# A change to a kernel

A Trainium2 kernel in raw Bass. Each change is traced through the code before it is run; then its result is given, and at the end why.

## The inputs

From the reference program:

~~~python
kernel_name = 'mk_vit_tower_cls_d2_tok_img1024_r4_274b4b'
~~~

The reference program's inputs, by name, type and shape:

~~~text
x: float32 [64, 3, 64, 64]
cls_tok: float32 [1, 1, 256]
L0_tok_W: float32 [768, 256]
L0_attn_Wr: float32 [256, 256]
L0_attn_Wk: float32 [256, 256]
L0_attn_Wv: float32 [256, 256]
L0_attn_Wo: float32 [256, 256]
L0_attn_r_mu: float32 [256]
L0_attn_k_mu: float32 [256]
L0_attn_v_mu: float32 [256]
L0_attn_w: float32 [256]
L0_attn_u: float32 [256]
L0_ffn_gate_w: float32 [1024, 256]
L0_ffn_up_w: float32 [1024, 256]
L0_ffn_down_w: float32 [256, 1024]
L0_ffn_s_in: float32 [1]
L0_ffn_s_in_down: float32 [1]
L1_attn_Wq: float32 [256, 1024]
L1_attn_Wk: float32 [256, 1024]
L1_attn_Wv: float32 [256, 1024]
L1_attn_Wo: float32 [1024, 256]
L1_attn_bo: float32 [256]
L1_ffn_gate_w: float32 [64, 256]
L1_ffn_gate_b: float32 [64]
L1_ffn_w1: float32 [64, 176, 256]
L1_ffn_w2: float32 [64, 256, 176]
L1_ffn_w3: float32 [64, 176, 256]
L1_ffn_ws1: float32 [352, 256]
L1_ffn_ws2: float32 [256, 352]
L1_ffn_ws3: float32 [352, 256]
~~~

## The kernel

This version passes the check below. Parts that the changes do not touch are left out, as marked.

~~~python
from contextlib import ExitStack
import concourse.bass as bass
from concourse import mybir
F32 = mybir.dt.float32
BF16 = mybir.dt.bfloat16
F32R = mybir.dt.float32r
I32 = mybir.dt.int32
U32 = mybir.dt.uint32
ALU = mybir.AluOpType
ACT = mybir.ActivationFunctionType
AX = mybir.AxisListType
RMAX = bass.bass_isa.ReduceOp.max
P = 128
B, T, D = 64, 17, 256
N = B * T
NT = -(-N // P)
DC = D // P
CH = 4
CW = N // CH
CB = B // CH
# ... lines 21 to 37 left out
E, TOPK, CAP = 64, 6, 128
EI = 176
EH = EI // 2
SI = 2 * EI
SIC = [(0, 128), (128, 256), (256, 352)]
SKIP = 8192
EB = 8
LATE = 4
SG = CAP // EB
XW = D + E + E // 2
# ... lines 48 to 54 left out
    return a.broadcast_to(shape)
def need(eng, semaphore, count):
    if not (isinstance(count, int) and count <= 0):
        eng.wait_ge(semaphore, count)
# ... lines 59 to 64 stand in the diff
    def restart(self, at=0):
        self.at = at
    def cut(self, shape, dt=F32):
        n = 1
# ... lines 69 to 81 left out
def build(nc, A, out):
    with ExitStack() as ctx:
        def sem(name):
            return ctx.enter_context(nc.semaphore(name))
# ... lines 86 to 89 left out
        ps = ctx.enter_context(nc.psum_tensor("ps", [P, 8, 512], F32))
# ... lines 91 to 93 left out
        ident = sb("ident", [P, P])
# ... lines 95 to 116 left out
        lay8 = sb("lay8_sb", [P, EB + SG + 1])
# ... lines 118 to 120 left out
        reg1 = Region(early.enter_context(nc.sbuf_tensor("region1", [P, R1W], F32)), R1W)
# ... lines 122 to 198 left out
        w2 = [reg1.cut([EH, 2, D]) for _ in range(4)]
# ... lines 200 to 215 left out
        group = reg2.cut([E, N], BF16)
# ... lines 217 to 219 left out
        code = reg2.cut([P, N])
        best8 = reg2.cut([P, EB])
        wide8 = reg2.cut([P, SG, EB])
        slotf = reg2.cut([P, E])
# ... lines 224 to 226 left out
        xb = [reg2.cut([P, XW]) for _ in range(EB)]
        assert reg2.at <= attn_at
        es = [reg2.cut([P, EI]) for _ in range(2)]
        eh = [reg2.cut([P, EI]) for _ in range(2)]
        xbT = [reg2.cut([P, DC, CAP]) for _ in range(2)]
# ... lines 232 to 259 left out
        spot_e = [nTh[:, 0, :], nTh[:, 1, :], nTl[:, 0, :], nTl[:, 1, :]]
        gate_l = cuts(at_word(R1 + gate_at, DC * E, "gate_low"), 0, [DC, E])
        w2_low = at_word(R1 + w2_at, 4 * 2 * D, "w2_low")
        w2_l = [cuts(w2_low, k * 2 * D, [2, D])[0:EH] for k in range(4)]
        ehT_h, ehT_l = ([cuts(pairs_low, (2 * u + k) * 2 * CAP, [2, CAP])[0:EH] for k in range(2)] for u in range(2))
# ... lines 265 to 268 left out
        w2_h = [cuts(high, k * 2 * D, [2, D])[0:EH] for k in range(2)]
# ... lines 270 to 350 left out
        s_w2 = sems("s_w2", 4)
# ... lines 352 to 360 left out
        s_hsh = sem("s_hsh")
        s_z = sem("s_z")
        s_h4 = sem("s_h4")
# ... lines 364 to 370 stand in the diff
        s_w2l = sem("s_w2l")
# ... lines 372 to 380 stand in the diff
        s_before = sem("s_before")
        s_group = sem("s_group")
        s_rep = sem("s_rep")
        s_val = sem("s_val")
        s_wide = sem("s_wide")
        s_tabps = sem("s_tabps")
        s_tab = sem("s_tab")
        s_slot = sem("s_slot")
        s_back = sems("s_back", NT)
        s_sum = sem("s_sum")
        s_late = sem("s_late")
# ... lines 392 to 394 left out
        def slot_of(table, e):
            return table[:, e:e + 1] if isinstance(e, int) else table[:, bass.ds(e, 1)]
# ... lines 397 to 399 left out
        def tiles(x, a, b):
            return x[:, a:b, :] if b < NT else x[0:rows(a), a, :]
        LN_PARTS = [(0, 6), (6, NT)]
# ... lines 403 to 408 stand in the diff
            return 4 + g % 4 if k == 2 else g % 2
        RKV = [(1, 0), (2, 0), (1, 1), (2, 1), (0, 0), (0, 1)]
        MIXED = {1: 2, 2: 4, 0: 6}
# ... lines 412 to 414 left out
        def _(sp):
# ... lines 416 to 449 left out
            sp.dma_start(lay8[:, :], A["lay8"]).then_inc(s_wo1, 16)
# ... lines 451 to 456 left out
            for e in range(4):
                sp.dma_start(w13[e], A["moe_w13"][e]).then_inc(s_w13[e], 16)
                sp.dma_start(w2[e], A["moe_w2"][e]).then_inc(s_w2[e], 16)
# ... lines 460 to 465 left out
                sp.dma_start(x_rows[t * P:t * P + rows(t), 0:D], xn[0:rows(t), t, :]).then_inc(s_xrow, 16)
            def load13(e, m):
                need(sp, s_eh13, e - 3)
# ... lines 469 to 475 stand in the diff
            sp.dma_start(x_rows[0:(NT - 1) * P, D:XW].rearrange("(t p) d -> p t d", p=P),
                         xpk[:, 0:NT - 1, :]).then_inc(s_xrow, 16)
            sp.dma_start(x_rows[(NT - 1) * P:N, D:XW], xpk[0:rows(NT - 1), NT - 1, :]).then_inc(s_xrow, 16)
# ... lines 479 to 484 left out
            for j in range(4):
                sp.wait_ge(s_add[j], 16 * (E - LATE) // 4)
# ... lines 487 to 495 left out
        def _(pool):
            nc.gpsimd.memset(ident[:, :], 0.0).then_inc(s_const, 1)
# ... lines 498 to 506 left out
            nc.gpsimd.affine_select(out=ident[:, :], in_=ident[:, :], compare_op=ALU.not_equal, fill=1.0, base=0,
# ... lines 508 to 510 left out
            nc.gpsimd.tensor_copy(ident_bf[:, :], ident[:, :]).then_inc(s_ident, 1)
# ... lines 512 to 556 left out
            nc.gpsimd.tensor_tensor(h[:, :, :], h[:, :, :], bc(bo, 1, NT), ALU.add).then_inc(s_hbo, 1)
# ... lines 558 to 568 left out
            for j in range(EB):
                nc.gpsimd.memset(xb[j], 0.0).then_inc(s_xbz, 1)
            pool.wait_ge(s_xbz, 9)
            nc.gpsimd.memset(first[:, :, 0:1], 0.0).then_inc(s_xbz, 1)
            nc.gpsimd.tensor_copy(spread_e, bc(ident[0:E, 0:E], 2, SG)).then_inc(s_xbz, 1)
            nc.gpsimd.iota(code, [[-1, N]], SKIP, 0, allow_small_or_imprecise_dtypes=True).then_inc(s_xbz, 1)
# ... lines 575 to 577 left out
            def gated_shared(k):
# ... lines 579 to 581 left out
                nc.gpsimd.tensor_tensor(hsh[0:m, ic, q * CW:(q + 1) * CW], shg[k % 3][0:m, :], shu[k % 3][0:m, :],
                                        ALU.mult).then_inc(s_hsh, 1)
            for k in range(9):
                gated_shared(k)
            pool.wait_ge(s_xrow, 16 * (NT + 2))
            pool.wait_ge(s_yzero, 16)
            last_token = pool.to_reg(N - 1)
            last_row = pool.to_reg(N * TOPK)
# ... lines 590 to 599 stand in the diff
            def put(e, m8):
                m = m8 % 4
                pool.wait_ge(s_yb, e + 1)
                pool.wait_ge(s_sld, e + 1)
                nc.gpsimd.indirect_dma_start(
# ... lines 605 to 614 stand in the diff
            for e in range(3, 5):
                gather(e, 0, e)
            gated_shared(10)
            gated_shared(11)
            run_steps(pool_step)
        @block.tensor
        def _(pe):
            def ln(k, lo=0, hi=len(groups)):
                pe.wait_ge(s_ident, 2)
                for g in range(lo, hi):
# ... lines 625 to 629 left out
                    for t in range(a, b):
                        for c in range(DC):
                            last = nc.tensor.transpose(
                                ps[:, ln_bank(k, g), c * 256 + (t - a) * P:c * 256 + (t - a) * P + rows(t)],
                                xn[0:rows(t), t, c * P:(c + 1) * P], ident[0:rows(t), 0:rows(t)])
                    last.then_inc(ln_tr[k], 1)
            def product(out, parts_a, parts_b, first, last):
                nc.tensor.matmul(out, parts_a[0], parts_b[0], start=first, stop=False)
                nc.tensor.matmul(out, parts_a[0], parts_b[1], start=False, stop=False)
                return nc.tensor.matmul(out, parts_a[1], parts_b[0], start=False, stop=last)
# ... lines 640 to 661 left out
            def transpose_weight(m):
                pe.wait_ge(s_wq, m + 1)
                for c in range(2):
# ... lines 665 to 667 left out
                    bank = ps[:, k % 2, :].bitcast(BF16)
                    for j in range(8):
                        src = wqb[m][:, j * D + c * P:j * D + (c + 1) * P] if m < 2 else \
# ... lines 671 to 711 left out
            def transpose_tokens(g):
                pe.wait_ge(s_xq, g + 1)
                pe.wait_ge(s_wT, 6 if g == 2 else 4)
                bank = ps[:, min(g, 1), :].bitcast(BF16)
# ... lines 716 to 730 left out
            def transpose_hidden(t):
# ... lines 732 to 734 left out
                bank = ps[:, 6, :].bitcast(BF16)
# ... lines 736 to 767 left out
            def attention(n, j):
# ... lines 769 to 773 left out
                if project:
# ... lines 775 to 797 left out
                    for g in range(4):
# ... lines 799 to 801 left out
                        for t in range(4):
                            mm = nc.tensor.transpose(
                                ps[:, b, t * P:(t + 1) * P],
                                vT[:, 16 * g + 4 * t:16 * g + 4 * t + 4, :].rearrange("p b t -> p (b t)"),
                                ident[:, :])
# ... lines 807 to 837 left out
            def shared(k):
                q, ic = k // 3, k % 3
                a, b = SIC[ic]
                for u in range(2):
                    n = 2 * k + u
                    bank = n % 4 if n < 6 else n % 2
                    if n >= 4:
                        pe.wait_ge(s_sh_ev, n - 3 if n < 6 else n - 1)
                    for c in range(DC):
                        cs = slice(q * CW, (q + 1) * CW)
# ... lines 848 to 861 stand in the diff
                    project(t, HP - 1, HP)
                else:
                    pe.wait_ge(s_h3, t - 3)
# ... lines 865 to 874 left out
            for q in range(CH):
# ... lines 876 to 880 left out
                cs = slice(q * CW, (q + 1) * CW)
                for c in range(DC):
                    mm = product(ps[0:E, 6 + q % 2, 0:CW], (gate_h[:, c, :], gate_l[:, c, :]),
                                 (nTh[:, c, cs], nTl[:, c, cs]), c == 0, c == 1)
                mm.then_inc(s_lq, 1)
            pe.wait_ge(s_lgT, CH)
            logits = ps[:, 4:6, :].rearrange("p a b -> p (a b)")
            nc.tensor.transpose(logits[:, (NT - 1) * E:NT * E], lgT[:, 0:P], ident[0:E, 0:E])
            for t in range(NT):
                mm = nc.tensor.transpose(logits[0:rows(t), t * E:(t + 1) * E], lgT[:, t * P:t * P + rows(t)], ident[0:E, 0:E])
            mm.then_inc(s_logit, 1)
            second_shared(0, 2)
            second_shared(1, 3)
# ... lines 894 to 905 left out
            second_shared(2, 4)
            second_shared(3, 2)
            shared(7)
            def spread_groups(bank, q, c):
# ... lines 910 to 947 stand in the diff
                    pe.wait_ge(s_xbT, n + 1)
                    pe.wait_ge(s_w13[m], 4 * (n - m) + 16)
                    need(pe, s_eh, n - 1)
                    for c in range(DC):
# ... lines 952 to 990 stand in the diff
            pe.wait_ge(s_late, LATE)
            pe.wait_ge(s_ehl, E)
            def late_sums(t, j, more):
                mm = None
                for u in range(2):
                    mm = nc.tensor.matmul(ps[0:rows(t), SUM_BANK[t], 0:D], spot_e[j][:, t * P:t * P + rows(t)],
                                          y_parts[j][:, u, :], start=(j == 0 and u == 0),
                                          stop=(j == LATE - 1 and u == 1 and not more))
                return mm
            def row_sums(t):
                pe.wait_ge(s_back[t], 16)
                for k in range(TOPK):
                    mm = nc.tensor.matmul(ps[0:rows(t), SUM_BANK[t], 0:D], ident[0:rows(t), 0:rows(t)],
                                          picked[t][0:rows(t), k * D:(k + 1) * D], start=False, stop=(k == TOPK - 1))
                mm.then_inc(s_sum, 1)
            for j in range(LATE - 1):
                pe.wait_ge(s_late, LATE + j + 1)
                for t in range(6):
                    late_sums(t, j, t in PE_TILES)
            pe.wait_ge(s_late, 2 * LATE)
            for t in range(6):
                late_sums(t, LATE - 1, t in PE_TILES).then_inc(s_sum, 1)
            for t in range(6, NT):
                if t == NT - 1:
                    pe.wait_ge(s_fin, 1)
                for j in range(LATE):
# ... lines 1017 to 1021 left out
        def _(act):
            def squares(k, lo, hi):
                for t in range(lo, hi):
                    r = slice(0, rows(t))
                    act.wait_ge((s_h0, s_h1, s_h2, s_h3)[k], t + 1)
                    nc.scalar.activation(xn[r, t, :], h[r, t, :], ACT.Square, scale=-float(D), bias=hsum[r, t:t + 1],
# ... lines 1028 to 1034 left out
            def ln(k, lo=0, hi=len(groups)):
                for g in range(lo, hi):
# ... lines 1037 to 1039 left out
                    nc.scalar.activation((nT if k < 2 else nTh)[:, :, a * P:a * P + w],
                                         ps[:, ln_bank(k, g), :].rearrange("p (c n) -> p c n", c=DC)[:, :, 0:w],
                                         ACT.Copy).then_inc(ln_nT[k], 1)
# ... lines 1043 to 1048 left out
            nc.scalar.activation(cls2[:, :], cls_raw[:, :], ACT.Copy).then_inc(s_cls, 1)
# ... lines 1050 to 1078 left out
            for s in (1, 2, 0):
                for c in range(DC):
                    nc.scalar.activation(mix[s][:, c, :].rearrange("p (b t) -> p b t", t=T)[:, :, 1:T],
                                         nT[:, c, :].rearrange("p (b t) -> p b t", t=T)[:, :, 0:T - 1],
                                         ACT.Copy, scale=omu[:, s, c:c + 1]).then_inc(s_shift, 1)
            def move_weight(m):
                for k in (2 * m, 2 * m + 1):
                    act.wait_ge(s_wtr, k + 1)
                    bank = ps[:, k % 2, :].bitcast(BF16)
                    if m < 2:
                        nc.scalar.activation(wT[m][:, k % 2, :], bank, ACT.Copy).then_inc(s_wT, 1)
                    else:
                        nc.scalar.activation(wT[2][:, :, (k % 2) * P:(k % 2 + 1) * P],
                                             bank.rearrange("p (j n) -> p j n", j=IC), ACT.Copy).then_inc(s_wT, 1)
            act.wait_ge(s_scanz, 1)
            n = 0
            for s, o in RKV:
                for q in range(CH):
                    act.wait_ge(s_rkv, n + 1)
                    src = ps[:, 2 + n % 6, 0:CW]
                    cs = slice(q * CW, (q + 1) * CW)
                    if s == 0:
                        nc.scalar.activation(sig[:, o, cs], src, ACT.Sigmoid).then_inc(s_rkv_ev, 1)
# ... lines 1102 to 1107 left out
                    else:
                        nc.scalar.activation(vv[:, o, cs], src, ACT.Copy).then_inc(s_rkv_ev, 1)
# ... lines 1110 to 1117 left out
            def move_tokens(g):
                act.wait_ge(s_xtr, g + 1)
                w = 2 * P + rows(3 * g + 2)
                nc.scalar.activation(xqT[:, :, g * 3 * P:g * 3 * P + w],
                                     ps[:, min(g, 1), :].bitcast(BF16)[:, 0:6 * P].rearrange(
                                         "p (c n) -> p c n", c=DC)[:, :, 0:w], ACT.Copy).then_inc(s_xqT, 1)
# ... lines 1124 to 1132 left out
            def high_part(n, j):
                act.wait_ge(s_wpair[j], 16 * (n // 2 + 1) if isinstance(n, int) else (n - j) * 8 + 16)
                nc.scalar.activation(wpair_h[j], wpair[j], ACT.Copy).then_inc(s_whi, 1)
# ... lines 1136 to 1139 left out
            for n in range(NT + 4):
                if n < NT:
# ... lines 1142 to 1145 left out
                    nc.scalar.activation(gate[n % 2][r, :], ps[r, 2:4, :].rearrange("p a b -> p (a b)"),
                                         ACT.Silu, scale=alp[r, 0:1]).then_inc(s_gate, 1)
# ... lines 1148 to 1153 left out
                if 0 <= n - 3 < NT:
# ... lines 1155 to 1158 left out
                    nc.scalar.activation(hqT[t % 2][:, :, 0:rows(t)],
                                         ps[:, 6, :].bitcast(BF16).rearrange("p (j n) -> p j n", j=IC)[:, :, 0:rows(t)],
                                         ACT.Copy).then_inc(s_hqT, 1)
# ... lines 1162 to 1174 left out
            def move(n, j):
                first = 0 if isinstance(n, int) and n == 0 else 4 * HPF * n - 8
                if not (isinstance(n, int) and n == HP):
                    for k in range(12):
# ... lines 1179 to 1184 left out
                        src = ps[:, q, 0:CW]
                        if k // 4 == 0:
                            nc.scalar.activation(qT[:, CB * q:CB * (q + 1), 0:T], src.rearrange("p (b t) -> p b t", t=T),
                                                 ACT.Copy, scale=0.125).then_inc(s_evac, 1)
# ... lines 1189 to 1194 left out
                        else:
                            nc.scalar.activation(vT[:, CB * q:CB * (q + 1), 0:T], src.rearrange("p (b t) -> p b t", t=T),
                                                 ACT.Copy).then_inc(s_evac, 1)
                    for g in range(4):
                        act.wait_ge(s_fill, first + 13 + g)
                        nc.scalar.activation(vp[j][:, 4 * g:4 * g + 4, :].rearrange("p a b -> p (a b)"), ps[:, g, :],
                                             ACT.Copy).then_inc(s_evac, 1)
                    first += 16
                if not (isinstance(n, int) and n == 0):
                    for g in range(8):
                        act.wait_ge(s_fill, first + 1 + g)
                        for hd in range(2):
# ... lines 1207 to 1210 left out
                            ins = nc.scalar.activation(
                                dst.rearrange("p (k w) -> p k w", k=2),
                                ps[f, g % 4, 0:4 * GW].rearrange("p (k h w) -> p k h w", k=2, h=2)[:, :, hd, :], ACT.Copy)
                        ins.then_inc(s_evac, 1)
            act.wait_ge(s_zero, 3)
            for n in range(HP + 1):
                if n == HP:
                    exponents(n - 1)
                    act.wait_ge(s_moew, 16 * 7)
                    for k in range(2):
                        nc.scalar.activation(shared_h[k], shared_w[k], ACT.Copy)
                    nc.scalar.activation(gate_h, gate_w, ACT.Copy).then_inc(s_whi, 1)
                move(n, n % 2)
            def shared_halves(k):
                m = SIC[k % 3][1] - SIC[k % 3][0]
                if k >= 3:
                    act.wait_ge(s_hsh, k - 2)
                for u, (dst, func) in enumerate(((shg, ACT.Silu), (shu, ACT.Copy))):
                    act.wait_ge(s_sh, 2 * k + u + 1)
                    bank = (2 * k + u) % 4 if k < 3 else u
                    nc.scalar.activation(dst[k % 3][0:m, :], ps[0:m, bank, 0:CW], func).then_inc(s_sh_ev, 1)
# ... lines 1232 to 1242 left out
            for q in range(CH):
                act.wait_ge(s_lq, q + 1)
                nc.scalar.activation(lgT[:, q * CW:(q + 1) * CW], ps[0:E, 6 + q % 2, 0:CW], ACT.Copy).then_inc(s_lgT, 1)
            nc.scalar.activation(gsum[:, 0:1], mhalf[:, 0:1], ACT.Exp)
            act.wait_ge(s_glg, 1)
            nc.scalar.activation(lg, lg, ACT.Exp).then_inc(s_gexp, 1)
            nc.scalar.activation(spare, mhalf[:, 0:1], ACT.Silu)
            for k in range(3, 3 * CH):
# ... lines 1251 to 1285 stand in the diff
            chain = [0]
            def link(ins):
                chain[0] += 1
# ... lines 1289 to 1291 left out
            def add_rows(t, bank, scale, done):
                r = slice(0, rows(t))
                V.scalar_tensor_tensor(out=h[r, t, :], in0=ps[r, bank, 0:D], scalar=scale, in1=h[r, t, :], op0=ALU.mult,
                                       op1=ALU.add, accum_out=hsum[r, t:t + 1]).then_inc(done, 1)
# ... lines 1296 to 1304 left out
            def ln_variance(k, part):
                a, b = LN_PARTS[part]
                dve.wait_ge(s_sq, NT * k + b)
                V.tensor_scalar(veps[:, a:b], hvar[:, a:b], float(D) ** -3, EPS, ALU.mult, ALU.add).then_inc(ln_pow, 1)
            def ln_finish(k, part):
# ... lines 1310 to 1313 left out
                link(V.tensor_scalar(nwt[:, a:b], nwt[:, a:b], -0.5, 1.5, ALU.mult, ALU.add))
# ... lines 1315 to 1317 left out
            def block_scales(am, sc, low, scb, g, twice=False):
                link(V.tensor_scalar(sc[0], am, gs6[:, g:g + 1], 448.0, ALU.mult, ALU.min))
                link(V.tensor_scalar(low, sc[0], 2.0 ** -6, None, ALU.max))
                link(V.scalar_tensor_tensor(out=sc[1], in0=low, scalar=E_MAGIC, in1=sc[0], op0=ALU.mult, op1=ALU.add))
                if twice:
                    link(V.scalar_tensor_tensor(out=scb.rearrange("p (b r) -> p b r", r=2), in0=bc(low, 2, 2), scalar=E_MAGIC,
                                                in1=bc(sc[1], 2, 2), op0=ALU.mult, op1=ALU.subtract))
# ... lines 1325 to 1383 left out
            V.scalar_tensor_tensor(out=cls2[:, :], in0=cls2[:, :].bitcast(F32), scalar=cls_row[:, 1:2], in1=cls_raw[:, :],
                                   op0=ALU.mult, op1=ALU.add).then_inc(s_clsb, 1)
# ... lines 1386 to 1413 left out
            for i, s in enumerate((1, 2, 0)):
                for c in range(DC):
                    dve.wait_ge(s_shift, 2 * i + c + 1)
                    V.scalar_tensor_tensor(out=mix[s][:, c, :], in0=nT[:, c, :], scalar=rvec[:, s, c:c + 1],
                                           in1=mix[s][:, c, :], op0=ALU.mult, op1=ALU.add).then_inc(s_mix, 1)
            dve.wait_ge(s_msk, 4)
            by_t = lambda a: a.rearrange("p (b t) -> p b t", t=T)
            def gated_state(o):
                dve.wait_ge(s_rkv_ev, (5 + o) * CH)
                V.tensor_tensor(vv[:, o, :], sA[o], sig[:, o, :], ALU.mult).then_inc(s_y0, 1)
            for o in range(DC):
                dve.wait_ge(s_d0, 7)
                dve.wait_ge(s_rkv_ev, (2 * o + 1) * CH)
# ... lines 1427 to 1429 left out
                dve.wait_ge(s_rkv_ev, (2 * o + 2) * CH)
# ... lines 1431 to 1487 left out
            def low_part(n, j):
                dve.wait_ge(s_whi, n + 1)
                V.tensor_tensor(wpair_l[j], wpair[j], wpair_h[j].bitcast(F32), ALU.subtract).then_inc(s_wlo, 1)
# ... lines 1491 to 1550 left out
            def low_parts(k, lo, hi):
                for g in range(lo, hi):
# ... lines 1553 to 1555 left out
                    V.tensor_tensor(nTl[:, :, a * P:a * P + w],
                                    ps[:, ln_bank(k, g), :].rearrange("p (c n) -> p c n", c=DC)[:, :, 0:w],
                                    nTh[:, :, a * P:a * P + w].bitcast(F32), ALU.subtract).then_inc(ln_low[k], 1)
            def softmax(n, j):
                for half in range(2):
                    dve.wait_ge(s_qk, 2 * n + half + 1)
                    for hd in range(2):
                        bias = alibi[:, 2 * n + hd, :] if isinstance(n, int) else \
                            alibi[:, bass.ds(2 * n + hd, 1), :].rearrange("p a b -> p (a b)")
                        for q in range(4):
                            r = slice(SLOT * q, SLOT * q + SLOT)
                            s0 = GT * hd + 8 * half
                            last = V.tensor_tensor(
# ... lines 1569 to 1572 left out
                    last.then_inc(s_ext, 1)
# ... lines 1574 to 1577 left out
                V.tensor_tensor(s, s, bc(smx, 2, T), ALU.subtract).then_inc(s_sub, 1)
                dve.wait_ge(s_exp, n + 1)
                V.tensor_reduce(ssum, s, AX.X, ALU.add).then_inc(s_att, 1)
# ... lines 1581 to 1585 left out
                need(dve, s_spread, 4 * n)
# ... lines 1587 to 1597 left out
            for k in range(2):
                V.tensor_tensor(shared_l[k], shared_w[k], shared_h[k].bitcast(F32), ALU.subtract)
            V.tensor_tensor(gate_l, gate_w, gate_h.bitcast(F32), ALU.subtract).then_inc(s_wlo, 1)
# ... lines 1601 to 1609 left out
                    low_parts(3, 0, 2)
            ln_variance(3, 1)
            low_parts(3, 2, 3)
            ln_finish(3, 1)
# ... lines 1614 to 1620 stand in the diff
            prob, nth16 = xpk[:, :, 0:E], xpk.bitcast(BF16)[:, :, 2 * E:3 * E]
            link(V.tensor_reduce(gmx, logits, AX.X, ALU.max))
            V.tensor_tensor(lg, logits, bc(gmx, 2, E), ALU.subtract).then_inc(s_glg, 1)
            shared_sum(0, 2)
            dve.wait_ge(s_gexp, 1)
            link(V.tensor_reduce(gsum, lg, AX.X, ALU.add))
            link(V.reciprocal(gsum, gsum))
            link(V.tensor_tensor(prob, lg, bc(gsum, 2, E), ALU.mult))
            link(V.tensor_tensor(rank, prob, bc(gate_b, 1, NT), ALU.add))
# ... lines 1630 to 1640 left out
            link(V.tensor_tensor_scan(nth.rearrange("p t e -> p (t e)"), first.rearrange("p t e -> p (t e)"),
                                      selb.rearrange("p t e -> p (t e)"), 0.0, ALU.mult, ALU.add))
            V.tensor_copy(nth16, nth).then_inc(s_xpk, 1)
            shared_sum(1, 3)
            dve.wait_ge(s_before, 1)
            link(V.tensor_scalar(group32, ps[0:E, 5:8, :].rearrange("p a b -> p (a b)")[:, 0:N], 256.0 - 0.4375, G_MAGIC,
                                 ALU.add, ALU.add))
            V.tensor_scalar(group, group32, G_MAGIC, None, ALU.subtract).then_inc(s_group, 1)
            def mask_groups(src, a, w):
                V.scalar_tensor_tensor(out=val[:, a:a + w], in0=src, scalar=lay8[:, EB + SG:EB + SG + 1], in1=code[:, a:a + w],
                                       op0=ALU.is_equal, op1=ALU.mult).then_inc(s_val, 1)
            def best_slots(q):
# ... lines 1653 to 1663 stand in the diff
                        dve.wait_ge(s_got[e % 4], 4 * (e - e % 4) + 16)
                dve.wait_ge(s_slot, q + 1)
                V.tensor_scalar(sloti[:, to:to + EB], slotf[:, at:at + EB], 0.0, None, ALU.add).then_inc(s_tab, 1)
            shared_sum(2, 4)
            dve.wait_ge(s_rep, 3)
            mask_groups(ps[:, 5:8, :].rearrange("p a b -> p (a b)")[:, 0:N], 0, N)
            best_slots(0)
            widen_slots(0)
            shared_sum(3, 2)
            keep_slots(0)
            shared_sum(4, 3)
            dve.wait_ge(s_rep, 6)
            mask_groups(ps[:, 5:8, :].rearrange("p a b -> p (a b)")[:, 0:N], 0, N)
            best_slots(1)
            widen_slots(1)
            shared_sum(5, 4)
# ... lines 1680 to 1703 stand in the diff
                    need(dve, s_add[m], 4 * (n - 8 - m) + 16)
                    dve.wait_ge(s_slot, b + 1)
                    V.scalar_tensor_tensor(out=sld[m8], in0=slot_of(slotf, n), scalar=float(TOPK),
                                           in1=slot_of(xb[m8].bitcast(BF16), 2 * (D + E) + n), op0=ALU.mult,
# ... lines 1708 to 1733 stand in the diff
                dve.wait_ge(s_back[t], 16)
                p = picked[t][r, :].rearrange("p (k d) -> p k d", k=TOPK)
                link(V.tensor_tensor(p[:, 0:3, :], p[:, 0:3, :], p[:, 3:6, :], ALU.add))
                link(V.tensor_tensor(p[:, 0, :], p[:, 0, :], p[:, 1, :], ALU.add))
                link(V.tensor_tensor(h[r, t, :], h[r, t, :], p[:, 2, :], ALU.add))
                link(V.tensor_tensor(h[r, t, :], h[r, t, :], p[:, 0, :], ALU.add))
            def add_sums(t):
                r = slice(0, rows(t))
                dve.wait_ge(s_sum, NT + 1 + PE_TILES.index(t) if t in PE_TILES else t + 1)
                V.tensor_tensor(h[r, t, :], ps[r, SUM_BANK[t], 0:D], h[r, t, :], ALU.add).then_inc(s_fin, 1)
# ... lines 1744 to 1758 left out
def kernel(**inputs):
# ... lines 1760 to 1792 left out
    lay |= {
# ... lines 1794 to 1799 left out
        "lay8": np.concatenate([np.repeat(np.eye(8), 16, 0), np.tile(np.eye(16), (8, 1)),
# ... lines 1801 to 1809 left out
~~~

## The check

Each version is built for the chip and then run in the instruction-level simulator with its race detector on. The run must end, and the outputs must be finite and agree with the reference within bounds. A version can fail by a data race, a semaphore race, a deadlock, NaN or inf, wrong values, a read of memory that it has not written, or a refusal by the build. The simulator fills memory that was never written with NaN and refuses most reads of bytes that still belong to an earlier tile. The race detector takes semaphore waits and drains, with what follows from them, as order. Queue order serves between TensorE's matmuls and transposes, except in the row-tile case below; on another engine it does not order a compute instruction's write after an earlier compute instruction's read, whatever the distance. It also counts as data races, when nothing orders them, two engines on one PSUM bank and 32-partition quadrant, reads included; two matmuls from different row tiles of one tiling mode into one bank and quadrant; and two Pool instructions in which different Q7 cores both read or both write the same 16 partitions, the cores being counted from each operand's start partition. A wait on an engine's compute instruction covers its earlier compute instructions. Most reads of SBUF or PSUM bytes last written under another tensor's name are refused, padding included.

## Change 1, to the kernel above

~~~diff
--- before.py
+++ after.py
@@ -59,6 +59,12 @@
 def run_steps(step):
     for n in range(-5, E + 3):
         step(n, n // EB, n % EB)
+def tokens_turned(e):
+    return e + 1
+def hidden_turned(e):
+    return e + 4
+def rows_made(e):
+    return e + 5
 class Region:
     def __init__(self, tile, words):
         self.tile, self.words, self.at = tile, words, 0
@@ -364,7 +370,7 @@
         s_sld = sem("s_sld")
         s_got = sems("s_got", 4)
         s_xbz = sem("s_xbz")
-        s_xtb = sem("s_xtb")
+        s_step = sem("s_step")
         s_xbT = sem("s_xbT")
         s_ehl = sem("s_ehl")
         s_w2h = sem("s_w2h")
@@ -372,9 +378,7 @@
         s_eh13 = sem("s_eh13")
         s_es = sem("s_es")
         s_eh = sem("s_eh")
-        s_ehtr = sem("s_ehtr")
         s_ehT = sem("s_ehT")
-        s_y = sem("s_y")
         s_yb = sem("s_yb")
         s_add = sems("s_add", 4)
         s_xpk = sem("s_xpk")
@@ -403,6 +407,7 @@
         SUM_BANK = [0, 1, 2, 3, 4, 6, 5, 7, 0]
         PE_TILES = (1, 3, 5)
         MIX_BANK = [2, 3, 4, 5, 6, 7, 0, 1, 2]
+        HT_BANK = (4, 1)
         def ln_bank(k, g):
             if k == 3:
                 return (0, 1, 5, 4, 5)[g]
@@ -469,7 +474,7 @@
                 sp.dma_start(w13[m], A["moe_w13"][e] if isinstance(e, int) else
                              A["moe_w13"][bass.ds(e, 1)].rearrange("e p c n -> p (e c) n")).then_inc(s_w13[m], 16)
             def load2(e, m):
-                need(sp, s_y, e - 3)
+                need(sp, s_w2l, 2 * (e - 3))
                 sp.dma_start(w2[m], A["moe_w2"][e] if isinstance(e, int) else
                              A["moe_w2"][bass.ds(e, 1)].rearrange("e p c n -> p (e c) n")).then_inc(s_w2[m], 16)
             sp.wait_ge(s_xpk, 1)
@@ -590,10 +595,10 @@
             def gather(e, b, m8):
                 m = m8 % 4
                 at = EB * (b % 2) + m8
-                pool.wait_ge(s_tab, b + 1)
-                need(pool, s_xtb, e - 7)
-                need(pool, s_sld, e - 7)
-                need(pool, s_got[m], 4 * (e - 4 - m) + 16)
+                if m8 == 0:
+                    pool.wait_ge(s_tab, b + 1)
+                if e < EB:
+                    need(pool, s_got[m], 4 * (e - 4 - m) + 16)
                 nc.gpsimd.indirect_dma_start(
                     out=xb[m8], out_offset=None, in_=x_rows, in_offset=bass.IndirectOffsetOnAxis(ap=sloti[:, at:at + 1], axis=0),
                     bounds_check=last_token, oob_is_err=False).then_inc(s_got[m], 16)
@@ -605,10 +610,10 @@
                     out=y_rows, out_offset=bass.IndirectOffsetOnAxis(ap=sld[m8], axis=0), in_=yb[m], in_offset=None,
                     bounds_check=last_row, oob_is_err=False).then_inc(s_add[m], 16)
             def pool_step(n, b, m8):
+                if 0 <= n - 3 < E - LATE:
+                    put(n - 3, (m8 - 3) % EB)
                 if 5 <= n + 5 < E:
                     gather(n + 5, b + (m8 + 5) // EB, (m8 + 5) % EB)
-                if 0 <= n - 3 < E - LATE:
-                    put(n - 3, (m8 - 3) % EB)
             for e in range(3):
                 gather(e, 0, e)
             gated_shared(9)
@@ -848,14 +853,16 @@
                         mm = product(ps[0:b - a, bank, 0:CW], (shared_h[u][:, c, a:b], shared_l[u][:, c, a:b]),
                                      (nTh[:, c, cs], nTl[:, c, cs]), c == 0, c == 1)
                     mm.then_inc(s_sh, 1)
-            def second_shared(t, bank):
-                pe.wait_ge(s_hsh, 3 * -(-min((t + 1) * P, N) // CW))
-                need(pe, s_h4, t - 2)
+            def shared_rows(t, bank):
                 for ic in range(3):
                     w = SIC[ic][1] - SIC[ic][0]
                     mm = nc.tensor.matmul(ps[0:rows(t), bank, 0:D], hsh[0:w, ic, t * P:t * P + rows(t)],
                                           shared_w2[0:w, ic, :], start=(ic == 0), stop=(ic == 2))
-                mm.then_inc(s_z, 1)
+                return mm
+            def second_shared(t, bank):
+                pe.wait_ge(s_hsh, 3 * -(-min((t + 1) * P, N) // CW))
+                need(pe, s_h4, t - 2)
+                shared_rows(t, bank).then_inc(s_z, 1)
             pe.wait_ge(s_evac, 4 * HPF * HP)
             for t in range(NT):
                 if t < 4:
@@ -910,38 +917,50 @@
                 a, w = c * 512, min(512, N - c * 512)
                 e0 = EB * q
                 src = spread_e[:, e0:e0 + EB, :] if isinstance(q, int) else spread_e[:, bass.ds(e0, EB), :]
-                nc.tensor.matmul(ps[:, bank, 0:w], src.rearrange("p e g -> p (e g)"), group[:, a:a + w],
-                                 start=True, stop=True).then_inc(s_rep, 1)
+                return nc.tensor.matmul(ps[:, bank, 0:w], src.rearrange("p e g -> p (e g)"), group[:, a:a + w],
+                                        start=True, stop=True)
             def place_slots(q):
                 pe.wait_ge(s_wide, q + 1)
-                nc.tensor.matmul(ps[:, 6, 0:EB], wide8.rearrange("p g j -> p (g j)"), lay8[:, 0:EB],
-                                 start=True, stop=True).then_inc(s_tabps, 1)
+                return nc.tensor.matmul(ps[:, 6, 0:EB], wide8.rearrange("p g j -> p (g j)"), lay8[:, 0:EB],
+                                        start=True, stop=True)
             pe.wait_ge(s_xbz, 12)
             pe.wait_ge(s_group, 1)
             for c in range(3):
-                spread_groups(5 + c, 0, c)
+                spread_groups(5 + c, 0, c).then_inc(s_rep, 1)
             shared(8)
             shared(9)
-            place_slots(0)
+            place_slots(0).then_inc(s_tabps, 1)
             second_shared(4, 3)
             pe.wait_ge(s_tab, 1)
             for c in range(3):
-                spread_groups(5 + c, 1, c)
+                spread_groups(5 + c, 1, c).then_inc(s_rep, 1)
             second_shared(5, 4)
             shared(10)
-            place_slots(1)
+            place_slots(1).then_inc(s_tabps, 1)
             shared(11)
             pe.wait_ge(s_sh_ev, 6 * CH)
+            def turn_hidden(e, k):
+                pe.wait_ge(s_eh, e + 1)
+                need(pe, s_ehl, e - 1)
+                for c in range(2):
+                    mm = nc.tensor.transpose(ps[0:EH, HT_BANK[k % 2], c * P:(c + 1) * P], eh[k % 2][:, c * EH:(c + 1) * EH],
+                                             ident[:, :])
+                return mm
+            def second_product(e, k):
+                pe.wait_ge(s_ehl, e + 1)
+                pe.wait_ge(s_w2l, 2 * (e + 1))
+                need(pe, s_yb, e - 1)
+                if e < 2:
+                    pe.wait_ge(s_h4, 7 + 2 * e)
+                if e - 1 > E - LATE:
+                    pe.wait_ge(s_late, e - 1 - (E - LATE) + LATE)
+                for c in range(2):
+                    mm = product(ps[:, 5 + 2 * (k % 2), 0:D], (ehT_h[k % 2][:, c, :], ehT_l[k % 2][:, c, :]),
+                                 (w2_h[k % 2][:, c, :], w2_l[k][:, c, :]), c == 0, c == 1)
+                return mm
             def pe_step(n, b, m8):
                 m = m8 % 4
-                if 0 <= n + 1 < E:
-                    e, k = n + 1, (m + 1) % 4
-                    pe.wait_ge(s_got[k], 4 * (e - k) + 16)
-                    need(pe, s_xbT, e - 1)
-                    for c in range(DC):
-                        mm = nc.tensor.transpose(ps[:, k % 2, c * P:(c + 1) * P], xb[(m8 + 1) % EB][:, c * P:(c + 1) * P],
-                                                 ident[:, :])
-                    mm.then_inc(s_xtb, 1)
+                last = None
                 if n == 0:
                     pe.wait_ge(s_h4, 6)
                 if 0 <= n < E:
@@ -952,39 +971,39 @@
                         mm = nc.tensor.matmul(ps[:, 2 + m % 2, 0:2 * EI], xbT[m % 2][:, c, :], w13[m][:, c, :],
                                               start=(c == 0), stop=(c == DC - 1))
                     mm.then_inc(s_eh13, 1)
-                if 0 <= n - 1 < E:
-                    e, k = n - 1, (m - 1) % 4
-                    pe.wait_ge(s_eh, e + 1)
-                    need(pe, s_ehl, e)
-                    for c in range(2):
-                        mm = nc.tensor.transpose(ps[0:EH, 4, c * P:(c + 1) * P], eh[k % 2][:, c * EH:(c + 1) * EH],
-                                                 ident[:, :])
-                    mm.then_inc(s_ehtr, 1)
+                if n == 0:
+                    pe.wait_ge(s_hsh, 3 * CH)
+                    pe.wait_ge(s_slot, 2)
+                    shared_rows(6, 5)
+                    shared_rows(7, 6)
+                if 0 <= n - 1 < E - 1:
+                    last = turn_hidden(n - 1, (m - 1) % 4)
+                if n == 1:
+                    shared_rows(8, 7)
                 if 0 <= n - 2 < E:
-                    e, k = n - 2, (m - 2) % 4
-                    pe.wait_ge(s_ehl, e + 1)
-                    pe.wait_ge(s_w2l, 2 * (e + 1))
-                    need(pe, s_yb, e - 1)
-                    if e - 1 > E - LATE:
-                        pe.wait_ge(s_late, e - 1 - (E - LATE) + LATE)
-                    for c in range(2):
-                        mm = product(ps[:, 5 + 2 * (k % 2), 0:D], (ehT_h[k % 2][:, c, :], ehT_l[k % 2][:, c, :]),
-                                     (w2_h[k % 2][:, c, :], w2_l[k][:, c, :]), c == 0, c == 1)
-                    mm.then_inc(s_y, 1)
-                if m8 < 3 and 0 <= n < E - 2 * EB:
-                    q, c = b + 2, m8
+                    last = second_product(n - 2, (m - 2) % 4)
+                if n == E:
+                    last = turn_hidden(n - 1, (m - 1) % 4)
+                if m8 in (2, 4, 6) and 0 <= n < E - 2 * EB:
+                    q, c = b + 2, m8 // 2 - 1
                     if c:
                         pe.wait_ge(s_val, 3 * q - 4 + c)
                     else:
                         pe.wait_ge(s_tab, q)
+                        if b == 0:
+                            pe.wait_ge(s_h4, 8)
                     spread_groups(6, q, c)
-                if m8 == 3 and 0 <= b < 3:
-                    pe.wait_ge(s_val, 3 * b + 5)
-                    second_shared(6 + b, 6)
-                if m8 == 5 and 0 <= n < E - 2 * EB:
-                    if b < 3:
-                        pe.wait_ge(s_h4, 7 + b)
-                    place_slots(b + 2)
+                if m8 == 0 and EB <= n < E - EB:
+                    place_slots(b + 1)
+                if 0 <= n + 2 < E:
+                    e = n + 2
+                    pe.wait_ge(s_got[e % 4], 4 * (e - e % 4) + 16)
+                    need(pe, s_xbT, e)
+                    for c in range(DC):
+                        last = nc.tensor.transpose(ps[:, 0, c * P:(c + 1) * P], xb[e % EB][:, c * P:(c + 1) * P],
+                                                   ident[:, :])
+                if last is not None:
+                    last.then_inc(s_step, 1)
             run_steps(pe_step)
             pe.wait_ge(s_yb, E)
             pe.wait_ge(s_h4, NT)
@@ -1251,35 +1270,33 @@
                 shared_halves(k)
             def act_step(n, b, m8):
                 m = m8 % 4
-                if 0 <= n - 3 < E:
-                    e, k = n - 3, (m - 3) % 4
-                    act.wait_ge(s_y, e + 1)
+                if 0 <= n < E:
+                    act.wait_ge(s_eh13, n + 1)
+                    need(act, s_eh, n - 1)
+                    nc.scalar.activation(es[m % 2], ps[:, 2 + m % 2, 0:EI], ACT.Silu).then_inc(s_es, 1)
+                if 0 <= n - 1 < E:
+                    e, k = n - 1, (m - 1) % 4
+                    act.wait_ge(s_w2[k], 4 * (e - k) + 16)
+                    if e >= 2:
+                        act.wait_ge(s_step, rows_made(e - 2))
+                    nc.scalar.activation(w2_h[k % 2], w2[k], ACT.Copy).then_inc(s_w2h, 1)
+                    act.wait_ge(s_step, hidden_turned(e))
+                    nc.scalar.activation(ehT_h[k % 2], ps[0:EH, HT_BANK[k % 2], 0:2 * P].rearrange("p (c n) -> p c n", c=2),
+                                         ACT.Copy).then_inc(s_ehT, 1)
+                if 0 <= n + 2 < E:
+                    e, k = n + 2, (m + 2) % 4
+                    act.wait_ge(s_step, tokens_turned(e))
+                    nc.scalar.activation(xbT[k % 2], ps[:, 0, 0:2 * P].rearrange("p (c n) -> p c n", c=DC),
+                                         ACT.Copy).then_inc(s_xbT, 1)
+                if 0 <= n - 2 < E:
+                    e, k = n - 2, (m - 2) % 4
+                    act.wait_ge(s_step, rows_made(e))
                     if e < E - LATE:
                         need(act, s_add[k], 4 * (e - 4 - k) + 16)
                         nc.scalar.activation(yb[k], ps[:, 5 + 2 * (k % 2), 0:D], ACT.Copy).then_inc(s_yb, 1)
                     else:
                         nc.scalar.activation(y_parts[e - E + LATE][:, 0, :], ps[:, 5 + 2 * (k % 2), 0:D],
                                              ACT.Copy).then_inc(s_yb, 1)
-                if 0 <= n + 1 < E:
-                    e, k = n + 1, (m + 1) % 4
-                    act.wait_ge(s_xtb, e + 1)
-                    need(act, s_eh13, e - 1)
-                    nc.scalar.activation(xbT[k % 2], ps[:, k % 2, 0:2 * P].rearrange("p (c n) -> p c n", c=DC),
-                                         ACT.Copy).then_inc(s_xbT, 1)
-                if 0 <= n < E:
-                    act.wait_ge(s_eh13, n + 1)
-                    need(act, s_eh, n - 1)
-                    nc.scalar.activation(es[m % 2], ps[:, 2 + m % 2, 0:EI], ACT.Silu).then_inc(s_es, 1)
-                if 0 <= n - 1 < E:
-                    e, k = n - 1, (m - 1) % 4
-                    act.wait_ge(s_ehtr, e + 1)
-                    need(act, s_y, e - 1)
-                    nc.scalar.activation(ehT_h[k % 2], ps[0:EH, 4, 0:2 * P].rearrange("p (c n) -> p c n", c=2),
-                                         ACT.Copy).then_inc(s_ehT, 1)
-                if 0 <= n < E:
-                    act.wait_ge(s_w2[m], 4 * (n - m) + 16)
-                    need(act, s_y, n - 1)
-                    nc.scalar.activation(w2_h[m % 2], w2[m], ACT.Copy).then_inc(s_w2h, 1)
             run_steps(act_step)
         @block.vector
         def _(dve):
@@ -1614,7 +1631,8 @@
             low_parts(3, 3, len(groups))
             def shared_sum(t, bank):
                 r = slice(0, rows(t))
-                dve.wait_ge(s_z, t + 1)
+                if t < 6:
+                    dve.wait_ge(s_z, t + 1)
                 V.tensor_tensor(h[r, t, :], ps[r, bank, 0:D], h[r, t, :], ALU.add).then_inc(s_h4, 1)
             dve.wait_ge(s_logit, 1)
             logits = ps[:, 4:6, :].rearrange("p a b -> p (a b)")[:, 0:NT * E].rearrange("p (t e) -> p t e", e=E)
@@ -1653,11 +1671,13 @@
                 dve.wait_ge(s_val, q + 1 if q < 2 else 3 * q - 1)
                 link(V.max(best8, val))
             def widen_slots(q):
-                need(dve, s_tabps, q)
+                if q < 2:
+                    need(dve, s_tabps, q)
                 V.tensor_tensor(wide8, bc(best8, 1, SG), bc(lay8[:, EB:EB + SG], 2, EB), ALU.mult).then_inc(s_wide, 1)
             def keep_slots(q):
                 at, to = EB * q, EB * (q % 2)
-                dve.wait_ge(s_tabps, q + 1)
+                if q < 2:
+                    dve.wait_ge(s_tabps, q + 1)
                 V.tensor_scalar(slotf[:, at:at + EB], ps[:, 6, 0:EB], -1.0, float(SKIP), ALU.mult, ALU.add).then_inc(s_slot, 1)
                 for e in range(at - EB - 2, at - EB):
                     if e >= 0:
@@ -1680,24 +1700,10 @@
             keep_slots(1)
             def dve_step(n, b, m8):
                 m = m8 % 4
-                if m8 in (1, 2, 3) and 0 <= n < E - 2 * EB:
-                    q, c = b + 2, m8 - 1
-                    a, w = c * 512, min(512, N - c * 512)
-                    dve.wait_ge(s_rep, 3 * q + c + 1)
-                    mask_groups(ps[:, 6, 0:w], a, w)
-                if 0 <= n - 1 < E:
-                    k = (m - 1) % 4
-                    dve.wait_ge(s_w2h, n)
-                    V.tensor_tensor(w2_l[k][:, 0, :], w2[k][:, 0, :], w2_h[k % 2][:, 0, :].bitcast(F32),
-                                    ALU.subtract).then_inc(s_w2l, 1)
-                if m8 == 4 and 0 <= b < 3:
-                    shared_sum(6 + b, 6)
-                if m8 == 6 and 0 <= n < E - 2 * EB:
-                    keep_slots(b + 2)
                 if 0 <= n < E:
                     dve.wait_ge(s_es, n + 1)
                     dve.wait_ge(s_got[m], 4 * (n - m) + 16)
-                    need(dve, s_ehtr, n - 1)
+                    dve.wait_ge(s_step, hidden_turned(n - 2))
                     V.scalar_tensor_tensor(out=eh[m % 2], in0=es[m % 2], scalar=slot_of(xb[m8], D + n),
                                            in1=ps[:, 2 + m % 2, EI:2 * EI], op0=ALU.mult, op1=ALU.mult).then_inc(s_eh, 1)
                 if 0 <= n < E - LATE:
@@ -1708,26 +1714,38 @@
                                            op1=ALU.add).then_inc(s_sld, 1)
                 if 0 <= n - 1 < E:
                     e, k = n - 1, (m - 1) % 4
+                    dve.wait_ge(s_w2h, n)
+                    for c in range(2):
+                        V.tensor_tensor(w2_l[k][:, c, :], w2[k][:, c, :], w2_h[k % 2][:, c, :].bitcast(F32),
+                                        ALU.subtract).then_inc(s_w2l, 1)
                     dve.wait_ge(s_ehT, e + 1)
-                    need(dve, s_y, e - 1)
-                    V.tensor_tensor(ehT_l[k % 2], ps[0:EH, 4, 0:2 * P].rearrange("p (c n) -> p c n", c=2),
+                    V.tensor_tensor(ehT_l[k % 2], ps[0:EH, HT_BANK[k % 2], 0:2 * P].rearrange("p (c n) -> p c n", c=2),
                                     ehT_h[k % 2].bitcast(F32), ALU.subtract).then_inc(s_ehl, 1)
-                    V.tensor_tensor(w2_l[k][:, 1, :], w2[k][:, 1, :], w2_h[k % 2][:, 1, :].bitcast(F32),
-                                    ALU.subtract).then_inc(s_w2l, 1)
-                if 0 <= n - (E - 2) < LATE:
-                    j = n - (E - 2)
-                    dve.wait_ge(s_tab, E // EB)
-                    V.tensor_scalar(spot_e[j], code, slot_of(slotf, E - LATE + j), float(SKIP), ALU.add,
-                                    ALU.is_equal).then_inc(s_late, 1)
-                if E - LATE <= n - 3 < E:
-                    e, k = n - 3, (m - 3) % 4
+                if E - LATE <= n - 2 < E:
+                    e, k = n - 2, (m - 2) % 4
                     j = e - E + LATE
                     dve.wait_ge(s_yb, e + 1)
                     V.tensor_tensor(y_parts[j][:, 1, :], ps[:, 5 + 2 * (k % 2), 0:D], y_parts[j][:, 0, :].bitcast(F32),
                                     ALU.subtract).then_inc(s_late, 1)
-                if m8 == 4 and 0 <= n < E - 2 * EB:
-                    best_slots(b + 2)
-                    widen_slots(b + 2)
+                if n == 1:
+                    shared_sum(6, 5)
+                    shared_sum(7, 6)
+                if n == 2:
+                    shared_sum(8, 7)
+                if m8 == 1 and EB <= n < E - EB:
+                    keep_slots(b + 1)
+                if m8 in (3, 5, 7) and 0 <= n < E - 2 * EB:
+                    c = m8 // 2 - 1
+                    a, w = c * 512, min(512, N - c * 512)
+                    mask_groups(ps[:, 6, 0:w], a, w)
+                    if c == 2:
+                        best_slots(b + 2)
+                        widen_slots(b + 2)
+                if 0 <= n - (E - EB + 2) < LATE:
+                    j = n - (E - EB + 2)
+                    dve.wait_ge(s_tab, E // EB)
+                    V.tensor_scalar(spot_e[j], code, slot_of(slotf, E - LATE + j), float(SKIP), ALU.add,
+                                    ALU.is_equal).then_inc(s_late, 1)
             run_steps(dve_step)
             def add_rows_of(t):
                 r = slice(0, rows(t))
~~~

### Trace

1. Hunks in order.
- Helpers `tokens_turned` e+1, `hidden_turned` e+4, `rows_made` e+5.
- `s_step` replaces `s_xtb`, `s_ehtr` and `s_y`; `HT_BANK = (4, 1)`.
- `load2` waits on `s_w2l` instead of `s_y`.
- `gather` loses its `s_xtb` and `s_sld` waits and keeps `s_got` only for e < 8; `put` moves ahead of `gather`.
- `shared_rows` is split from `second_shared`; the spread and place increments move to the callers.
- `pe_step`: token transposes run two ahead in bank 0, hidden transposes use banks 4/1, shared rows 6–8 use banks 5, 6, 7, spreads are at m8 2/4/6 and `place_slots` at m8 0.
- `act_step` and `dve_step` are reordered onto `s_step`; slot waits go for q >= 2; `spot_e` moves to n = 58..61.

2. Does the `s_step` count match the helpers? `last` is set by the token transpose for n = -2..61, by the hidden transpose for n = 1..64 and by the second product for n = 2..65. So n = -2..65 each give one increment, and step n ends at n+3. Tokens e are turned at n = e-2, giving e+1. Hidden e is turned at n = e+1, giving e+4. Rows e are made at n = e+2, giving e+5. At n = 64 the second product of 62 and the turn of 63 share one increment, 67, and hidden_turned(63) = 67. The counts agree.

3. Is there a cycle? PE step n needs `s_ehl` n-1 (DVE step n-1), `s_eh` n (DVE step n-1) and `s_xbT` n+2 (ACT step n-1). ACT step n-1 needs at most `s_step` n+2, the end of PE step n-1. DVE step n-1 needs hidden_turned(n-3) = n+1 and `s_ehT` from ACT step n-1. Each edge points at an earlier step or, within one step, from DVE to ACT or from ACT to PE. At DVE n = 1 the value is 3, PE step 0, which waits on `s_h4` 6, `s_hsh` 12, `s_slot` 2 and gathers, all ahead of that point. No cycle appears.

4. Banks. Bank 0: writing tokens e waits `need(pe, s_xbT, e)`, the previous evacuation. Banks 4/1: `need(pe, s_ehl, e - 1)` covers ACT and DVE reads of e-2; bank 4's earlier `shared_sum(5, 4)` is covered by `s_h4` 6. Banks 5/7: `s_yb` e-1 covers e-2, and for e = 0, 1 `s_h4` 7 and 9 match sums 6 and 8. For e = 62, `s_late` 5 is four spots plus the read of expert 60. These close.

5. Bank 6 without `s_rep`: PE n = 2 spreads c = 0, and DVE n = 3 waits hidden_turned(1) = 5, the end of PE step 2. Spread c = 1 waits `s_val` 3 for q = 2, the first mask of that block. `place_slots(2)` at n = 8 waits `s_wide` 3 from DVE step 7. `keep_slots(2)` at DVE 9 waits value 11, PE step 8. Spread q = 3 at n = 10 waits `s_tab` 3. `shared_sum(7, 6)` comes before the first spread by `s_h4` 8. Ordered throughout.

6. Can `gather(n+5)` overwrite `xb` too soon? At n = 3, `put(0)` waits `s_sld` 1 and `s_yb` 1 before `gather(8)`. `s_sld` 1 follows DVE's two reads of `xb[0]`; `s_yb` 1 follows rows_made(0) = 5, PE step 2, after the transposes. The dropped `s_got` wait for expert 4 is implied, since PE step 2 transposes `xb[4]` after waiting its gather. At the last gather, n = 58, `put(55)` does the same for slot 7. The `xbT` reuse also closes: writing tokens n+2 waits PE step n's end, after its matmul read.

7. `load2`: the removed line is `need(sp, s_y, e - 3)`, which held the reload until the second product of expert e-4 was done. The new line is `need(sp, s_w2l, 2 * (e - 3))`, which holds it only until DVE has made both halves of that expert's `w2_l`. Does anyone still read those bytes? Raw `w2` is read by the ACT copy and the DVE subtract, and both precede that increment. But `w2_low = at_word(R1 + w2_at, 4 * 2 * D, "w2_low")` places `w2_l` at an offset in region 1 named for `w2`. Its size is the same 4·2·256 = 2048 words as the four `w2 = [reg1.cut([EH, 2, D]) ...]`. It has four slots where `w2_h` has two. The subtract therefore appears to work in place, as `gate_l` at `R1 + gate_at` does. The line defining `w2_at` is left out, but name, region, count and size agree.

8. Follow e = 4, m = 0. DVE step 1 writes `w2_l[0]` and raises `s_w2l` to 2. SP may then start `w2[0] <- moe_w2[4]`. PE reads `w2_l[0]` in `second_product(0, 0)` at step 2, itself waiting `s_w2l` 2. DMA write and PE read are released by the same increment, with nothing between them. The `load13` calls ahead of it on SP add only `s_eh13` 3, the first product in PE step 2. A middle trip, e = 20, is alike: `s_w2l` 34 releases the reload and also the product of expert 16 at PE step 18. The Trainium skill's overview says engines are independent and unsynchronised access to the same memory is a real hazard. The SP loop calling `load2` is partly left out; no printed wait there covers the product.

9. Remaining: `w2_h[k % 2]` waits rows_made(e-2), the earlier reader. `ehT_h` comes after that wait, and `ehT_l` follows `s_ehT`. `wide8` and `best8` reuse follows through `s_tabps` 2 or PE's `s_step`. `spot_e` follows `s_tab` 8, reached at DVE step 49.

10. Weighing: the step counter, banks, slots and gathers close. The reload of `w2` over `w2_l`, still to be read by PE, has lost its order from expert 4 on. The likely first report is a data race between the SP load and the second-product matmul. The remaining doubt is the unseen `w2_at`.

Verdict before the run: it fails with a data race (chance of passing: 10 in 100).

### Result

The version failed with a data race.

~~~text
RaceCondition: Single-core race (core 0)
WRITE(region1) without proper synchronization with prior op READ(w2_low) which is PE instruction #1751, but this WRITE is only synchronized with PE instructions through #1747. The current op is SDMA packets on HWDGE queue of SP (qSPDynamicHW) engines 0,1,2,3,4,5,6,7,8,9,10 (#60 on engine 0).
Prior Instruction I-3057 :  PE Matmult out=[dt.float32@ps_set+2560:[[4096, 128], [1, 256]]] in=[dt.float32r@w2_low_set:[[2048, 88], [1, 256]], dt.float32r@pairs_low_set:[[1536, 88], [1, 128]]] start_tensor_calc=False stop_tensor_calc=False tile_size=(128, 128) tile_position=(0, 0) 
Current Instruction I-136 :  SP DMACopy wait:S[s_w2l]>=2 out=[dt.float32@region1_set+9296:[[11500, 88], [1, 512]]] in=[dt.float32@moe_w2_set+180224:[[512, 88], [1, 512]]] queue=qSPDynamicHW mode=Copy oob_is_err=True cce_op=AluOpType.bypass single_packet=False ant_dge_precooked=True  update:S[s_w20]+=16
~~~

## Trying a fix

Steps 7 and 8 found it: the SP load waiting S[s_w2l]>=2 is load2(4) writing region1, while PE #1751 still reads w2_low in expert 0's second product. The reload must wait for that product: rows_made(e - 4), so s_step 5 for expert 4.

~~~diff
--- before.py
+++ after.py
@@ -475,5 +475,5 @@
                              A["moe_w13"][bass.ds(e, 1)].rearrange("e p c n -> p (e c) n")).then_inc(s_w13[m], 16)
             def load2(e, m):
-                need(sp, s_w2l, 2 * (e - 3))
+                need(sp, s_step, rows_made(e - 4))
                 sp.dma_start(w2[m], A["moe_w2"][e] if isinstance(e, int) else
                              A["moe_w2"][bass.ds(e, 1)].rearrange("e p c n -> p (e c) n")).then_inc(s_w2[m], 16)
~~~

PE step e - 2 ends with s_step at e + 1, after the second product of expert e - 4; that product follows the DVE subtract and ACT copy, so every reader precedes the reload. That PE step needs no weights of expert e, so no cycle appears. The count comes from one engine in order. The remaining risk is another fault among the reordered banks, slots or gathers that the first report hid. Chance of passing: 84 in 100.

The patched version passed the check.

The run confirms that the patched version passes the check; it was not run on a chip. The patch cures the fault: at `rows_made(e - 4)`, PE has done the second product of expert e - 4, the last reader of the slot. It gives up only the earlier release of `w2` that the change took from `s_w2l`; the reload now also waits for the rest of that PE step, its token transposes included. The rest of the change stays.

## Why change 1 failed

The rule that decides the case, from the message and the check, is that a write must be ordered after an earlier read of the same bytes. Before the change, `need(sp, s_y, e - 3)` gave that order, because `s_y` counted finished second products. The skill's overview calls unsynchronised access to the same memory a real hazard, so a chip could get wrong weights (not run).

The trace in hindsight. The forecast was right. Steps 7 and 8 decided it and hold: they left the reload and the product behind the same count, and the first case traced, e = 4, is the load that the message names. Step 7 rested on the left-out `w2_at` when it inferred that `w2_l` lies over `w2`; the conflict of `region1` with `w2_low` settles that. Step 8's doubt about the partly left-out SP loop is settled too. The patched version passed, so the run showed no second fault behind the first.

To carry over. When a buffer's reload is moved from a consumer's semaphore to a producer's, check whether that producer's output lies over the buffer being reloaded. If it does, the reload must be ordered after every reader of that output.
